# A change to a kernel

A Trainium2 kernel in Tile. Each change is traced through the code before it is run; then its result is given, and at the end why.

## The inputs

From the reference program:

~~~python
kernel_name = 'mk_conv_preact_d4_conv_nchw256_9f6c7f'
~~~

The reference program's inputs, by name, type and shape:

~~~text
x: float32 [4, 256, 64, 64]
L0_conv_conv_w: float32 [256, 256]
L0_conv_bn1_g: float32 [256]
L0_conv_bn1_b: float32 [256]
L0_conv_bn1_m: float32 [256]
L0_conv_bn1_v: float32 [256]
L0_conv_dw_w: float32 [256, 1, 3, 3]
L0_conv_dw_b: float32 [256]
L0_conv_dwbn_g: float32 [256]
L0_conv_dwbn_b: float32 [256]
L0_conv_dwbn_m: float32 [256]
L0_conv_dwbn_v: float32 [256]
L0_conv_off_w: float32 [72, 256]
L0_conv_off_b: float32 [72]
L0_conv_mask_w: float32 [36, 256]
L0_conv_mask_b: float32 [36]
L0_conv_inproj_w: float32 [256, 256]
L0_conv_inproj_b: float32 [256]
L0_conv_outproj_w: float32 [256, 256]
L0_conv_outproj_b: float32 [256]
L0_conv_bn2_g: float32 [256]
L0_conv_bn2_b: float32 [256]
L0_conv_bn2_m: float32 [256]
L0_conv_bn2_v: float32 [256]
L0_conv_se_down_w: float32 [64, 256]
L0_conv_se_down_b: float32 [64]
L0_conv_se_up_w: float32 [256, 64]
L0_conv_se_up_b: float32 [256]
L0_conv_fc1_w: float32 [1024, 256]
L0_conv_fc1_b: float32 [1024]
L0_conv_fc2_w: float32 [256, 1024]
L0_conv_fc2_b: float32 [256]
L1_conv_qkv_w: float32 [768, 256, 1, 1]
L1_conv_qkv_bn_scale: float32 [768]
L1_conv_qkv_bn_bias: float32 [768]
L1_conv_agg_dw_w: float32 [768, 1, 5, 5]
L1_conv_agg_dw_b: float32 [768]
L1_conv_agg_pw_w: float32 [768, 1, 1, 1]
L1_conv_agg_pw_b: float32 [768]
L1_conv_proj_w: float32 [256, 512, 1, 1]
L1_conv_proj_bn_scale: float32 [256]
L1_conv_proj_bn_bias: float32 [256]
L2_conv_weights: float32 [589824, 1]
L3_conv_theta_w: float32 [128, 256]
L3_conv_theta_b: float32 [128]
L3_conv_phi_w: float32 [128, 256]
L3_conv_phi_b: float32 [128]
L3_conv_g_w: float32 [128, 256]
L3_conv_g_b: float32 [128]
L3_conv_wz_w: float32 [256, 128]
L3_conv_wz_b: float32 [256]
~~~

## The kernel

This version passes the check below. Parts that the changes do not touch are left out, as marked.

~~~python
from contextlib import ExitStack
from functools import partial
from itertools import cycle
import concourse.bass as bass
import concourse.tile as tile
from concourse import mybir
from concourse.masks import make_identity
F32 = mybir.dt.float32
I32 = mybir.dt.int32
AF = mybir.ActivationFunctionType
ALU = mybir.AluOpType
AX = mybir.AxisListType
PSUM = bass.MemoryType.PSUM
DRAM = bass.MemoryType.DRAM
P = 128
N, C, H, W = 4, 256, 64, 64
HW = H * W
KT = C // P
NB = HW // 512
NT = HW // P
G, PT = 4, 9
Q = G * PT
CT = 8
NCH = NT // CT
RP, WR, UR, BR = 14, 4, 2, 16
RS, BP = RP * PT, RP * BR
BLOCKS = [(p0, min(BP, HW - p0)) for p0 in range(0, HW, BP)]
OB = 16
TY, TX = H + 2, W + 3
LEADS = 12, 14, 16, 18
SLOPE = 0.01
CONVOLVE, OFFSETS, BINARY = NB * 9 + 26, 60, 62
FEED = NB * 40 + 8
LINEAR, LAST = 930, 620
STEPS = 900
CONV, SECOND = NB * 22.5 + 11, 555
EPS_BN = 1e-5
EPS_GN = 1e-5
EPS_ATT = 1e-5
VEC = {}
# ... lines 41 to 50 left out
NVEC = _at
ROWS = {"inproj_b": (0, C), "offmask_b": (C, 3 * Q), "g_b": (C + 3 * Q, P)}
NROWS = C + 3 * Q + P
CON = {"bd": (0, P), "oh": (P, 16), "bx": (P + 16, Q), "by": (P + 16 + Q, CT * Q),
       "gi": (P + 16 + Q + CT * Q, Q), "sel": (P + 16 + 2 * Q + CT * Q, 4 * P),
       "own": (P + 16 + 2 * Q + CT * Q + 4 * P, OB)}
NCON = P + 16 + 2 * Q + CT * Q + 4 * P + OB
class Net:
    def __init__(self, ctx, tc, a, out):
        self.tc, self.nc, self.a, self.out, self.kept = tc, tc.nc, a, out, []
        e = ctx.enter_context
        self.cp = e(tc.tile_pool(name="const", bufs=1, side="left"))
        self.ps1 = e(tc.tile_pool(name="ps1", bufs=1, space=PSUM))
        self.mm = e(tc.tile_pool(name="mm", bufs=3, space=PSUM))
        self.banks, self.alone = cycle(["mm"]), False
        self.dp = e(tc.tile_pool(name="scratch", bufs=1, space=DRAM))
    def ps(self, name="ps"):
        tag = next(self.banks)
        return (self.mm if tag == "mm" else self.ps1).tile([P, 512], F32, name=name, tag=tag)
    def long(self):
        return self.ps1.tile([P, 512], F32, name="ps", tag=next(self.idle)) if self.alone else self.ps()
    def rsqrt(self, pool, v, eps, cols, name):
        nc = self.nc
        ve = pool.tile([P, cols], F32, name=name + "_ve")
        nc.vector.tensor_scalar(ve, v, eps, None, ALU.add)
        r = pool.tile([P, cols], F32, name=name + "_r")
        nc.scalar.activation(r, ve, AF.Sqrt)
        nc.vector.reciprocal(r, r)
        t = pool.tile([P, cols], F32, name=name + "_t")
# ... lines 80 to 84 left out
    def stats(self, st, x, b):
        for k in range(KT):
            self.nc.vector.bn_stats(st[:, k, b, :], x[:, k])
    def groupnorm(self, pool, st, name):
        nc = self.nc
        mv = pool.tile([P, KT, 2], F32, name=name + "_mv")
# ... lines 91 to 95 left out
        mg = pool.tile([P, KT], F32, name=name + "_mg")
        nc.vector.tensor_copy(mg, pg[:, 0:KT])
        d = pool.tile([P, KT], F32, name=name + "_d")
# ... lines 99 to 105 left out
        bi = pool.tile([P, KT], F32, name=name + "_bi")
# ... lines 107 to 109 left out
    def folded(self, pool, out, w, sc, bi, name):
        nc = self.nc
        n = w.shape[2] // P
        ps = self.ps(name + "_pb")
        for m in range(n):
            for k in range(KT):
                nc.tensor.matmul(ps[:, m:m + 1], w[:, k, m * P:(m + 1) * P], bi[:, k:k + 1], start=k == 0, stop=k == KT - 1)
        add = pool.tile([P, n], F32, name=name + "_add")
        nc.vector.tensor_copy(add, ps[:, 0:n])
        for k in range(KT):
            nc.scalar.activation(out[:, k], w[:, k], AF.Identity, scale=sc[:, k:k + 1])
        return add
    def block(self, pool, src, b, name, **more):
        t = pool.tile([P, KT, 512], F32, name=name, **more)
        self.nc.sync.dma_start(t, src[:, :, b * 512:(b + 1) * 512])
        return t
    def vec(self, name, i=0, n=1):
        at = VEC[name][0] + i
        return self.v[:, at:at + n]
    def con(self, name):
        at, n = CON[name]
        return self.cn[:, at:at + n]
    def row(self, name):
        at, n = ROWS[name]
        return self.rows[:, at:at + n]
    def leaky(self, pool, out, ps, bias, low):
        nc = self.nc
        t = pool.tile([P, 512], F32, name="lk")
        nc.scalar.activation(t, ps, AF.Identity, bias=low, scale=SLOPE)
        nc.vector.scalar_tensor_tensor(out, ps, bias, t, ALU.add, ALU.max)
    def depthwise(self, acc, src, w, k, rows, cols, r0, bias=None, step=lambda cost: cost, out=None):
        nc = self.nc
        for t in range(k * k):
# ... lines 143 to 149 left out
            else:
                nc.vector.tensor_scalar(acc, s, wt, None, ALU.mult)
            if self.alone or t % 3 == 2 or t == k * k - 1:
                yield step(1.3 if self.alone else 3.9)
    def products(self, pool, acc, src, w, k, rows, cols, r0, bias, step):
        nc = self.nc
        for t in range(k * k):
            s = src[:, r0 + t // k:r0 + t // k + rows, t % k:t % k + cols]
            if t:
                m = pool.tile([P, rows, cols], F32, name="m", tag="product", bufs=3)
                nc.scalar.activation(m, s, AF.Copy, scale=w[:, t:t + 1])
                nc.gpsimd.tensor_tensor(acc, acc, m, ALU.add)
            else:
                nc.scalar.activation(acc, s, AF.Identity, bias=bias, scale=w[:, t:t + 1])
            yield step(0.5)
    def setup(self):
        nc, cp, a = self.nc, self.cp, self.a
        self.v = cp.tile([P, NVEC], F32, name="vec")
        nc.sync.dma_start(self.v, a["vec"])
        self.cn = cp.tile([P, NCON], F32, name="con")
        nc.sync.dma_start(self.cn, a["con"])
        self.rows = cp.tile([P, NROWS], F32, name="rows")
        nc.sync.dma_start(self.rows, a["rows"])
        self.ow = cp.tile([P, G, C], F32, name="ow")
        nc.sync.dma_start(self.ow, a["outproj_wT"])
        self.ident = cp.tile([P, P], F32, name="ident")
        make_identity(nc, self.ident)
        self.ones = cp.tile([P, P], F32, name="ones")
        nc.vector.memset(self.ones, 1.0)
        self.bd8 = cp.tile([P, P], F32, name="bd8")
# ... lines 180 to 182 left out
        sh = cp.tile([P, 6], F32, name="bn_sh")
# ... lines 184 to 193 left out
        self.low1 = cp.tile([P, 8], F32, name="low1")
        nc.vector.tensor_scalar(self.low1, self.vec("fc1_b", n=8), SLOPE, None, ALU.mult)
        self.b5 = cp.tile([P, 6], F32, name="b5")
        nc.vector.tensor_tensor(self.b5, self.vec("agg_dw_b", n=6), self.vec("agg_pw_w", n=6), ALU.mult)
        nc.vector.tensor_tensor(self.b5, self.b5, self.vec("agg_pw_b", n=6), ALU.add)
        self.zero = cp.tile([P, TX * 2], F32, name="zero")
# ... lines 200 to 210 left out
    def binarise(self):
        nc = self.nc
        parts = [(k, slice(t, t + 3)) for k in range(KT) for t in range(0, 9, 3)]
        with self.tc.tile_pool(name="bin", bufs=1, side="left") as sp, \
                self.tc.tile_pool(name="bin2", bufs=2, side="left") as bp:
            def real(part):
                k, t = part
                w = bp.tile([P, 3, C], F32, name="w")
                nc.sync.dma_start(w, self.a["w2T"][:, k, t])
                return w
            sums = sp.tile([P, 6, C], F32, name="sums")
            for i, part in enumerate(parts):
                w = real(part)
                yield 1
                t = bp.tile([P, 3, C], F32, name="t")
# ... lines 226 to 231 left out
            scale = sp.tile([P, C], F32, name="scale")
            nc.scalar.activation(scale, ps[:, 0:C], AF.Copy, scale=1.0 / (C * 9))
            yield 2
            for part in parts:
                w = real(part)
                yield 1
                t = bp.tile([P, 3, C], F32, name="t")
                s = bp.tile([P, 3, C], F32, name="s")
# ... lines 240 to 247 left out
                u = bp.tile([P, 4, C], F32, name="u")
# ... lines 249 to 256 left out
    def weights(self, pool):
        nc = self.nc
        w = {}
        for key, name, n in (("cw", "conv_wT", C), ("iw", "inproj_wT", C), ("mw", "offmask_wT", 3 * Q)):
            w[key] = pool.tile([P, KT, n], F32, name=key)
            nc.sync.dma_start(w[key], self.a[name])
        ps = self.ps()
        for m in range(KT):
            dg = pool.tile([P, P], F32, name=f"dg{m}")
            nc.vector.tensor_scalar(dg, self.ident, self.inv[:, m:m + 1], None, ALU.mult)
            nc.tensor.matmul(ps[:, m * P:(m + 1) * P], self.ones, dg, start=True, stop=True)
        for k in range(KT):
            nc.vector.tensor_tensor(w["cw"][:, k], w["cw"][:, k], ps[:, 0:C], ALU.mult)
        return w
    def convolve(self, n, w, sp, bp, pads, used):
        nc, a = self.nc, self.a
        src = a["x"][n].rearrange("(k p) s -> p k s", p=P)
        st = sp.tile([P, KT, NB, 6], F32, name="st")
# ... lines 275 to 277 left out
        for b in range(NB):
            xs.append(self.block(bp, src, b, "x", bufs=NB))
            self.stats(st, xs[b], b)
            yield 1.5
        sc, bi = yield from self.groupnorm(sp, st, "g0")
        cw = sp.tile([P, KT, C], F32, name="cwf")
        sh = self.folded(sp, cw, w["cw"], sc, bi, "g0")
        nc.vector.tensor_tensor(sh, sh, self.sh[:, 0:KT], ALU.add)
        low = sp.tile([P, KT], F32, name="low")
# ... lines 287 to 297 left out
        yield 2
        new = lambda c: self.padded(bp, KT, 18, 1, c, bufs=3)
        rw = lambda v: v.rearrange("p (r w) -> p r w", w=W)
        later, now = {}, 0
        def after(lag, f, *args):
            later.setdefault(now + lag, []).append(partial(f, *args))
        def write(to, v):
            if n:
                nc.sync.dma_start(to, v)
            else:
                self.kept.append((to, v))
        def convolved(b, x, yb, m):
            ps = self.ps1.tile([P, 512], F32, name="cv", tag="vk")
            for k in range(KT):
                nc.tensor.matmul(ps, cw[:, k, m * P:(m + 1) * P], x[:, k], start=k == 0, stop=k == KT - 1)
            t = bp.tile([P, 512], F32, name="lk")
            after(1, lambda: nc.scalar.activation(t, ps, AF.Identity, bias=low[:, m:m + 1], scale=SLOPE))
            after(1, lambda: nc.vector.scalar_tensor_tensor(yb[:, m], ps, sh[:, m:m + 1], t, ALU.add, ALU.max))
            after(2, spread, b, yb, m)
        def spread(b, yb, m):
            self.spread({c: p[:, m] for c, p in own.items()}, rw(yb[:, m]), b, 1)
            if m:
                write(self.y_d[n][:, :, b * 512:(b + 1) * 512], yb)
                c, h = divmod(b, 2)
                for ready in [c - 1] * (b > 0 and not h) + [c] * (b == NB - 1):
                    pads.append((n, ready, own.pop(ready)))
        def projected(b, x, yb, xo, j2):
            ps = self.ps().rearrange("p (j o) -> p j o", o=C)
            for j in range(2):
                at = (2 * j2 + j) * P
                for k in range(KT):
                    nc.tensor.matmul(ps[:, j], yb[:, k, at:at + P], w["iw"][:, k], start=k == 0, stop=k == KT - 1)
            after(1, added, b, x, yb, xo, j2, ps)
        def added(b, x, yb, xo, j2, ps):
            nc.vector.tensor_tensor(xo[:, 2 * j2:2 * j2 + 2, :], ps,
                                    self.row("inproj_b").unsqueeze(1).to_broadcast([P, 2, C]), ALU.add)
            nc.vector.scalar_tensor_tensor(x[:, j2], yb[:, j2], self.vec("fc2_b", j2), x[:, j2], ALU.add, ALU.add)
            if not j2:
                return
            write(self.xy_d[n][:, :, b * 512:(b + 1) * 512], x)
            for r in range(2):
                for s in range(2):
                    for j in range(4):
                        yi = 8 * b + 2 * j + r + 1 - s
                        nc.sync.dma_start(
                            tab[:, yi, 1:W + 1, s, :].rearrange("g x c -> x g c"),
                            xo[r * 64:(r + 1) * 64, j, :].rearrange("p (g c) -> p g c", g=G))
        def steps():
            last = None
            for b in range(NB + 1):
                if b < NB:
                    x = xs[b]
                    yb = bp.tile([P, KT, 512], F32, name="yc", bufs=3)
                for m in range(KT):
                    if b < NB:
                        if not m and (not b or b % 2 and b // 2 + 1 < NCH):
                            need[now + 1] = (b + 1) // 2
                        convolved(b, x, yb, m)
                    yield 2
                    if last:
                        if not m:
                            xo = bp.tile([P, 4, C], F32, name="xo")
# ... lines 360 to 363 left out
        for cost in steps():
            yield cost
            now += 1
            if now in need:
                while len(own) + len(pads) - len(used) > 2:
                    yield 0
                own[need[now]] = new(need[now])
            for f in later.pop(now, ()):
                f()
    def shifts(self, first, last, mw, bp, pads, used):
        for i in range(first, last):
            while i >= len(pads):
                yield 0
            yield from self.offsets(*pads[i], mw, bp, used)
    def padded(self, pool, k, rows, pad, c, name="pad", **more):
        t = pool.tile([P, k, rows, W + 2 * pad], F32, name=name, **more)
        edges = [t[:, :, :, 0:pad], t[:, :, :, W + pad:]]
        edges += [t[:, :, 0:pad, pad:W + pad]] * (c == 0) + [t[:, :, rows - pad:, pad:W + pad]] * (c == NCH - 1)
        for v in edges:
            self.nc.vector.memset(v, 0.0)
        return t
    def spread(self, pads, v, b, pad, first=None):
        nc = self.nc
        c, h = divmod(b, 2)
        own = pads[c][:, pad + 8 * h:pad + 8 * h + 8, pad:W + pad]
        if first:
            first(own)
        else:
            nc.scalar.copy(own, v)
        if h and c + 1 < NCH:
            nc.scalar.copy(pads[c + 1][:, 0:pad, pad:W + pad], (own if first else v)[:, 8 - pad:8])
        if c and not h:
            nc.scalar.copy(pads[c - 1][:, 16 + pad:, pad:W + pad], (own if first else v)[:, 0:pad])
    def offsets(self, n, c, y, mw, bp, used):
        nc = self.nc
        t = bp.tile([P, KT, 1024], F32, name="t", bufs=1)
        for k in range(KT):
            acc = self.ps1.tile([P, 16, W], F32, name="agg", tag="agg")
            yield from self.depthwise(acc, y[:, k], self.w3[:, k], 3, 16, W, 0, bias=self.sh[:, 2 + k:3 + k])
            yield 2
            nc.scalar.activation(t[:, k], acc.rearrange("p r w -> p (r w)"), AF.Identity, scale=SLOPE)
            yield 2
            nc.vector.tensor_tensor(t[:, k], acc.rearrange("p r w -> p (r w)"), t[:, k], ALU.max)
            yield 3
        used.append(c)
        off = bp.tile([P, CT, 2 * Q], F32, name="off")
        ml = bp.tile([P, CT, Q], F32, name="ml")
        for h in range(2):
# ... lines 412 to 419 left out
            yield 3
        yield from self.coordinates(bp, n, c, off, ml)
    def coordinates(self, bp, n, c, off, ml):
        nc = self.nc
        M = CT * Q
        loc = bp.tile([P, 2, M], F32, name="loc")
        o4 = off.rearrange("p t (q d) -> p t q d", d=2)
        tq = lambda v: v.rearrange("p (t q) -> p t q", q=Q)
        nc.vector.tensor_tensor(tq(loc[:, 0]), o4[:, :, :, 0],
                                self.con("bx").unsqueeze(1).to_broadcast([P, CT, Q]), ALU.add)
        nc.vector.scalar_tensor_tensor(tq(loc[:, 1]), o4[:, :, :, 1], float(2 * CT * c), tq(self.con("by")), ALU.add, ALU.add)
        nc.vector.tensor_scalar(loc, loc, -1.0, float(W), ALU.max, ALU.min)
        li = bp.tile([P, 2, M], I32, name="li")
        nc.vector.tensor_copy(li, loc)
        f0 = bp.tile([P, 2, M], F32, name="f0")
        nc.vector.tensor_copy(f0, li)
        gt = bp.tile([P, 2, M], F32, name="gt")
# ... lines 437 to 441 left out
        t1 = bp.tile([P, M], F32, name="t1")
        nc.vector.scalar_tensor_tensor(t1, f0[:, 1], float(TX), f0[:, 0], ALU.mult, ALU.add)
        sd = bp.tile([P, CT, PT, G * 5], F32, name="sd")
        gq = lambda v: v.rearrange("p (t g q) -> p t g q", g=G, q=PT)
        nc.vector.tensor_tensor(
            sd.bitcast(I32)[:, :, :, 0:G].rearrange("p t q g -> p t g q"), gq(t1),
# ... lines 448 to 450 left out
        mx = bp.tile([P, CT * G], F32, name="mx")
        bc = lambda v: v.unsqueeze(2).to_broadcast([P, CT * G, PT])
        nc.vector.tensor_reduce(mx, mg, AX.X, ALU.max)
        nc.vector.tensor_tensor(mg, mg, bc(mx), ALU.subtract)
# ... lines 455 to 462 left out
        for xt, wx in ((0, w0[:, 0]), (1, loc[:, 0])):
            ax = bp.tile([P, M], F32, name="ax")
# ... lines 465 to 471 left out
    def sample(self, n, ssum):
        nc, sp = self.nc, self.sp
        table = self.tab[n].rearrange("g y x s c -> (g y x) (s c)")
        blocks, images, at, dp, dT, po, later = {}, {}, {}, {}, {}, {}, {}
        def halves(name):
            t = self.ps1.tile([P, 2, 256], F32, name=name, tag=name)
            return cycle([t[:, 0], t[:, 1]])
        accs, dps = halves("acc"), halves("dp")
        def load(b):
            p0, np_ = BLOCKS[b]
            whole, part = np_ // RP, np_ % RP
            nr = whole + (part > 0)
            sl = sp.tile([P, BR, G * 5], F32, name="sl")
            rows = self.s_d[n][p0 * PT:p0 * PT + nr * RS, :].rearrange("(r p) f -> p r f", p=RS)
            more = self.s_d[n][p0 * PT + RS:p0 * PT + (nr + 1) * RS, :].rearrange("(r p) f -> p r f", p=RS)
            nc.sync.dma_start(sl[0:RS, 0:nr], rows)
            nc.sync.dma_start(sl[RS:P, 0:nr], more[0:P - RS])
            rounds = [(r, RP) for r in range(whole)] + [(whole, part)] * (part > 0)
            blocks[b] = sl, rounds
        def weigh(b, r):
            sl, rounds = blocks[b]
            nu = min(WR, len(rounds) - r)
            wm = self.gp.tile([P, WR, 4 * G, OB], F32, name="wm")
            sh = [P, nu, 4 * G, OB]
            nc.vector.tensor_tensor(
                wm[:, 0:nu], self.con("own").unsqueeze(1).unsqueeze(1).to_broadcast(sh),
                sl[:, r:r + nu, G:].unsqueeze(3).to_broadcast(sh), ALU.mult)
            return wm
        def gathered(sl, wm, acc, r):
            r4, acc = r % WR, acc[:, r % UR * P:(r % UR + 1) * P]
            g = self.gp.tile([P, G, 256], F32, name="g", bufs=7)
            for i in range(G):
                nc.gpsimd.indirect_dma_start(
                    out=g[:, i, :], out_offset=None, in_=table,
                    in_offset=bass.IndirectOffsetOnAxis(ap=sl.bitcast(I32)[:, r, i:i + 1], axis=0))
            for x in range(2):
                for i in range(G):
                    nc.tensor.matmul(acc[32 * i:32 * i + 32, :], wm[:, r4, 4 * i + 2 * x:4 * i + 2 * x + 2, :],
                                     g[:, i, x * P:(x + 1) * P], start=x == 0, stop=x == 1)
        def moved(acc, nu, u):
            at[u] = sp.tile([P, UR, P], F32, name="at")
            nc.scalar.copy(at[u].rearrange("p v c -> p (v c)")[:, 0:nu * P], acc[:, 0:nu * P])
        def turned(nu, u):
            dp[u] = next(dps).rearrange("p (v g s o) -> p v g s o", v=UR, g=G, s=2)
            for v in range(nu):
                nc.tensor.transpose(dp[u][:, v].rearrange("p g s o -> p (g s o)"), at[u][:, v], self.ident)
        def spread(unit, b, u):
            if b not in dT:
                p0, np_ = BLOCKS[b]
                dT[b] = sp.tile([P, G, BP], F32, name="dT", bufs=1)
                images[b] = sp.tile([P, KT, BP], F32, name="yb")
                nc.sync.dma_start(images[b][:, :, 0:np_], self.y_d[n][:, :, p0:p0 + np_])
            full = sum(1 for _, m in unit if m == RP)
            for v0, v1, m in ((0, full, RP), (full, len(unit), unit[-1][1])):
                for s in range(2):
                    if v0 < v1:
# ... lines 528 to 532 left out
        def project(b, m):
            np_ = BLOCKS[b][1]
            po[m] = self.ps("po")
            for k in range(G):
                nc.tensor.matmul(po[m][:, 0:np_], self.ow[:, k, m * P:(m + 1) * P], dT[b][:, k, 0:np_], start=k == 0, stop=k == G - 1)
        def add(b, m):
            ym = images[b][:, m, 0:BLOCKS[b][1]]
            nc.vector.tensor_tensor(ym, po[m][:, 0:BLOCKS[b][1]], ym, ALU.add)
        def finish(b, m):
            p0, np_ = BLOCKS[b]
            ym = images[b][:, m, 0:np_]
            nc.scalar.activation(ym, ym, AF.Identity, bias=self.sh[:, 4 + m:5 + m],
                                 scale=self.inv[:, 4 + m:5 + m], accum_out=ssum[:, m, b:b + 1])
            if m == KT - 1:
                nc.sync.dma_start(self.x2_d[n][:, :, p0:p0 + np_], images[b][:, :, 0:np_])
# ... lines 548 to 550 left out
        for i, (b, r) in enumerate(order):
            for f in later.pop(i, ()):
                f()
            sl, rounds = blocks[b]
            if r % UR == 0:
                acc = next(accs)
            gathered(sl, wm, acc, r)
            if r == 0 and b + 1 < len(BLOCKS):
                load(b + 1)
            ends = r + 1 == len(rounds)
            if r % WR == 0:
                if r + WR < len(rounds):
                    nxt = weigh(b, r + WR)
                elif b + 1 < len(BLOCKS):
                    nxt = weigh(b + 1, 0)
            if r % UR == UR - 1 or ends:
                unit = rounds[r - r % UR:r + 1]
                todo = [partial(moved, acc, len(unit), i), partial(turned, len(unit), i), partial(spread, unit, b, i)]
                todo = list(enumerate(todo, i + 1))
                if ends:
                    todo += [(i + 4 + m + j, partial(f, b, m)) for m in range(KT) for j, f in enumerate((project, add, finish))]
                for j, f in todo:
                    later.setdefault(j, []).append(f)
            if r % WR == WR - 1 or ends:
                wm = nxt
            yield 1
        for i in sorted(later):
            for f in later[i]:
                f()
    def feedforward(self, n, ssum, st):
        nc, tc, a = self.nc, self.tc, self.a
        with tc.tile_pool(name=f"fa{n}", bufs=1, side="right") as sp, \
                tc.tile_pool(name=f"fb{n}", bufs=2, side="right") as bp:
            f1 = sp.tile([P, KT, 4 * C], F32, name="f1")
            nc.sync.dma_start(f1, a["fc1_wT"])
            f2 = sp.tile([P, 4 * KT, C], F32, name="f2")
            nc.sync.dma_start(f2, a["fc2_wT"])
            sd = sp.tile([P, KT, 64], F32, name="sd")
            nc.sync.dma_start(sd, a["se_down_wT"])
            su = sp.tile([64, C], F32, name="su")
            nc.sync.dma_start(su, a["se_up_wT"])
            mean = sp.tile([P, KT], F32, name="mean")
# ... lines 593 to 597 left out
            dn = sp.tile([64, 1], F32, name="dn")
            nc.scalar.activation(dn, ps[0:64, 0:1], AF.Relu, bias=self.vec("se_down_b")[0:64])
            yield 2
            ex = sp.tile([P, KT], F32, name="ex")
# ... lines 602 to 608 left out
            for b in range(NB):
                x2 = self.block(bp, self.x2_d[n], b, "x2f")
                xy = self.block(bp, self.xy_d[n], b, "xyf")
                hm = bp.tile([P, 4 * KT, 512], F32, name="hm", bufs=1)
# ... lines 613 to 627 left out
    def layer1(self, n, st, st2):
        nc, tc, a = self.nc, self.tc, self.a
        rw = lambda v: v.rearrange("p (r w) -> p r w", w=W)
        fl = lambda v: v.rearrange("p r w -> p (r w)")
        with tc.tile_pool(name=f"la{n}", bufs=1, side="right") as sp, \
                tc.tile_pool(name=f"lb{n}", bufs=2, side="right") as bp:
            qw = sp.tile([P, KT, 3 * C], F32, name="qw")
            nc.sync.dma_start(qw, a["qkv_wT"])
            pw = sp.tile([P, 4, C], F32, name="pw")
            nc.sync.dma_start(pw, a["proj_wT"])
            sc, bi = yield from self.groupnorm(sp, st, "g1")
            qb = self.folded(sp, qw, qw, sc, bi, "g1")
            nc.vector.tensor_tensor(qb, qb, self.vec("qkv_s", n=6), ALU.mult)
            nc.vector.tensor_tensor(qb, qb, self.vec("qkv_b", n=6), ALU.add)
            yield 6
            ln = sp.tile([P, 4, P], F32, name="ln")
            ld = sp.tile([P, 4, 64], F32, name="ld")
            nc.vector.memset(ld, 0.0)
            later, count, aside = [], 0, None
            room = lambda bufs, more=1: bufs + more * self.alone
            def step(cost, chains=False):
                nonlocal count
                count += chains
                if later and (not self.alone or count % 2 or not chains):
                    later.pop(0)()
                if chains:
                    if count % 8 == 6 if self.alone else count in LEADS:
                        next(made, None)
                    if count % 2 and aside:
                        next(aside, None)
                return cost
            sums = self.ps1.tile([P, 2, 2, P], F32, name="vk", tag="vk")
            ks = [sp.tile([P, 2, NB], F32, name=f"ks{t}") for t in range(2)]
            ready = []
            def rows():
                for t, tiles in enumerate(((2, 4), (3, 5), (0, 1))):
                    new = lambda c: [self.padded(bp, 1, 20, 2, c, f"pad{i}", bufs=room(3, 2)) for i in range(2)]
                    pads = {0: new(0)}
                    for b in range(NB):
                        c, h = divmod(b, 2)
                        x = self.block(bp, self.x3_d[n], b, "xr")
                        if h and c + 1 < NCH:
                            pads[c + 1] = new(c + 1)
                        got = []
                        for i, m in enumerate(tiles):
                            ps = self.ps()
                            for k in range(KT):
                                nc.tensor.matmul(ps, qw[:, k, m * P:(m + 1) * P], x[:, k], start=k == 0, stop=k == KT - 1)
                            bn = {"bias": qb[:, m:m + 1], "scale": self.vec("qkv_s", m)}
                            dst = {j: p[i][:, 0] for j, p in pads.items()}
                            if t < 2:
                                v = bp.tile([P, 512], F32, name="v", tag=f"v{i}")
                                added = {} if i else {"accum_out": ks[t][:, 0, b:b + 1]}
                                nc.scalar.activation(v, ps, AF.Relu, **bn, **added)
                                self.spread(dst, rw(v), b, 2)
                                got.append(v)
                            else:
                                self.spread(dst, None, b, 2, lambda own: nc.scalar.activation(own, rw(ps), AF.Relu, **bn))
                            if i:
                                if got:
                                    outer(t, 0, *got, t == 0 and b == 0, False)
                                for j in [c - 1] * (b > 0 and not h) + [c] * (b == NB - 1):
                                    ready.append((t, tiles, j, [p[:, 0] for p in pads.pop(j)]))
                            yield
            def aggregate(pd, i, name, done, relu=True, **more):
                acc = self.ps1.tile([P, 16, W], F32, name="agg", tag="agg")
                out = bp.tile([P, 16, W], F32, name=name, tag="ag", bufs=3)
                yield from self.depthwise(acc, pd, self.w5[:, i], 5, 16, W, 0, bias=self.b5[:, i:i + 1],
                                          step=lambda cost: step(cost, True), out=out)
                end(out, done, relu, **more)
            def products(pd, i, name, done, relu=True, **more):
                out = bp.tile([P, 16, W], F32, name=name, tag="av2", bufs=3)
                yield from self.products(bp, out, pd, self.w5[:, i], 5, 16, W, 0, self.b5[:, i:i + 1], lambda cost: cost)
                end(out, done, relu, **more)
            def end(out, done, relu, **more):
                if relu:
                    later.append(lambda: nc.scalar.activation(out, out, AF.Relu, **more))
                done(out)
            def outer(t, kind, kv, vv, first, last):
                at = [slice(i, i + 256) for i in range(0, kv.shape[1], 256)]
                kts = []
                def turned(cs):
                    pt = self.ps("pt").rearrange("p (s j c) -> p s j c", s=2, j=2)
                    for j in range(2):
                        nc.tensor.transpose(pt[:, 0, j], kv[:, cs][:, j * P:(j + 1) * P], self.ident)
                        nc.tensor.transpose(pt[:, 1, j], vv[:, cs][:, j * P:(j + 1) * P], self.ident)
                    kts.append(bp.tile([P, 2, 2, P], F32, name="kt", tag="kt", bufs=4))
                    nc.scalar.copy(kts[-1], pt)
                def added(i):
                    for j in range(2):
                        nc.tensor.matmul(sums[:, t, kind], kts[i][:, 0, j], kts[i][:, 1, j],
                                         start=first and i + j == 0, stop=last and i + 1 == len(at) and j == 1,
                                         skip_group_check=True)
                def both(i):
                    if i < len(at):
                        turned(at[i])
                    if i:
                        added(i - 1)
                later.extend(partial(both, i) for i in range(len(at) + 1))
            def summed(t):
                for kind in range(2):
                    j = 2 * kind + t
                    nc.vector.tensor_tensor(ln[:, j], sums[:, t, kind], self.con("bd"), ALU.mult)
                    kk = sp.tile([P, 1], F32, name=f"kk{j}")
                    nc.vector.tensor_reduce(kk, ks[t][:, kind, 0:(NB, NCH)[kind]], AX.X, ALU.add)
                    nc.vector.tensor_scalar(ld[:, j, 16 * j:16 * j + 16], self.con("oh"), kk, None, ALU.mult)
            def output(c, qp, aq):
                qh = [[q[:, 2 + 8 * h:10 + 8 * h, 2:W + 2] for q in qp] + [v[:, 8 * h:8 * h + 8, :] for v in aq] for h in range(2)]
                rd, xv, ot = [], [], {}
                def dens():
                    pd = self.ps("den")
                    for h in range(2):
                        for j in range(4):
                            nc.tensor.matmul(pd[64 * h:64 * h + 64], ld[:, j], qh[h][j], start=j == 0, stop=j == 3)
                    rd.append(bp.tile([P, 512], F32, name="rd", tag="v1"))
                    nc.vector.tensor_scalar(rd[0], pd, EPS_ATT, None, ALU.add)
                    nc.vector.reciprocal(rd[0], rd[0])
                def head(h, j):
                    if not j:
                        xv.append(self.block(bp, self.x3_d[n], 2 * c + h, "xq", bufs=1))
                    pn = self.ps("num")
                    nc.tensor.matmul(pn, ln[:, j], qh[h][j], start=True, stop=True)
                    hs = slice(64 * h, 64 * h + 64)
                    pb = self.ps("rden")
                    nc.tensor.matmul(pb, self.con("sel")[hs, j * P:(j + 1) * P], rd[0][hs], start=True, stop=True)
                    ot[h, j] = bp.tile([P, 512], F32, name="ot", tag="kt", bufs=4)
                    nc.scalar.copy(ot[h, j], pn)
                    nc.vector.tensor_tensor(ot[h, j], ot[h, j], pb, ALU.mult)
                def proj(h, m):
                    b, x = 2 * c + h, xv[h]
                    ps = self.ps()
                    for j in range(4):
                        nc.tensor.matmul(ps, pw[:, j, m * P:(m + 1) * P], ot[h, j], start=j == 0, stop=j == 3)
                    r = bp.tile([P, 512], F32, name="pr", tag="v0")
                    nc.scalar.activation(r, ps, AF.Relu, bias=self.vec("proj_b", m), scale=self.vec("proj_s", m))
                    nc.vector.tensor_tensor(x[:, m], x[:, m], r, ALU.add)
                    if m == KT - 1:
                        self.stats(st2, x, b)
                        nc.sync.dma_start(self.x4_d[n][:, :, b * 512:(b + 1) * 512], x)
                later.append(dens)
                for h in range(2):
                    later.extend([partial(head, h, j) for j in range(4)] + [partial(proj, h, m) for m in range(KT)])
            def chains():
                for _ in range(3 * NCH):
                    while not ready:
                        next(made)
                        yield None
                    t, tiles, c, pd = ready.pop(0)
                    got = {}
                    def done(i, v, t=t, c=c, pd=pd, got=got):
                        got[i] = v
                        if len(got) < 2:
                            return
                        if t == 2:
                            return output(c, pd, [got[0], got[1]])
                        outer(t, 1, fl(got[0]), fl(got[1]), False, c == NCH - 1)
                        if c == NCH - 1:
                            later.append(partial(summed, t))
                    for i, m in enumerate(tiles):
                        more = {} if t == 2 or i else {"accum_out": ks[t][:, 1, c:c + 1]}
                        yield pd[i], m, ("ak", "av")[i], partial(done, i), t == 2 or not i, more
            made, number = rows(), 0
            if self.alone:
                for _ in range(8):
                    next(made)
                    yield step(1)
            every = chains()
            def chain():
                while not (args := next(every)):
                    yield step(3)
                return args
            while number < 6 * NCH:
                count = 0 if not self.alone and number % 2 == 0 else count
                *args, more = yield from chain()
                if self.alone:
                    *slow, smore = yield from chain()
                    aside = products(*slow, **smore)
                    yield from aggregate(*args, **more)
                    *args, more = yield from chain()
                    yield from aggregate(*args, **more)
                    while next(aside, None):
                        pass
                    number += 3
                else:
                    yield from aggregate(*args, **more)
                    number += 1
            while later:
                yield step(4)
    def layer2(self, n, st, st3, side="left"):
        nc, tc = self.nc, self.tc
        with tc.tile_pool(name=f"ca{n}", bufs=1, side=side) as sp, \
                tc.tile_pool(name=f"cb{n}", bufs=2, side=side) as bp:
            w = sp.tile([P, KT, 3, 4, C], F32, name="w2")
            nc.sync.dma_start(w, self.w2_d)
            sc, bi = yield from self.groupnorm(sp, st, "g2")
            add = lambda out, a, b, op=ALU.add: (nc.gpsimd if self.alone else nc.vector).tensor_tensor(out, a, b, op)
            def normed(b):
                lo, hi = max(8 * b - 1, 0), min(8 * b + 9, H)
                xp = bp.tile([P, KT, 10, W + 2], F32, name="xp", bufs=1)
                for v in [xp[:, :, :, 0:1], xp[:, :, :, W + 1:]] + [xp[:, :, 0:1, 1:W + 1]] * (b == 0) \
                        + [xp[:, :, 9:10, 1:W + 1]] * (b == NB - 1):
                    nc.vector.memset(v, 0.0)
                for k in range(KT):
                    v = xp[:, k, lo - 8 * b + 1:hi - 8 * b + 1, 1:W + 1]
                    nc.sync.dma_start(v, self.x4_d[n][:, k, lo * W:hi * W].rearrange("p (r w) -> p r w", w=W))
                    nc.scalar.activation(v, v, AF.Identity, bias=bi[:, k:k + 1], scale=sc[:, k:k + 1])
                d = xp.rearrange("p k r (x d) -> p k r x d", d=2)
                return [d[:, :, :, c // 2:c // 2 + W // 2, c % 2] for c in range(4)]
            def parts(d):
                v = bp.tile([P, 4, KT, 10, W // 2], F32, name="xd")
                add(v[:, 0], d[0], d[2], ALU.subtract)
                add(v[:, 1], d[1], d[3], ALU.subtract)
                yield
                add(v[:, 2], d[1], d[2])
                add(v[:, 3], d[2], d[1], ALU.subtract)
                yield v
            def leave(b, m, half, ps, xv):
                y = xv[:, m].rearrange("p (q d) -> p d q", d=2)
                if not half:
                    nc.vector.tensor_tensor(y, y, ps, ALU.add)
                    return
                nc.vector.tensor_tensor(y, y, ps[:, 0:1].to_broadcast([P, 2, 256]), ALU.add)
                nc.vector.tensor_tensor(y[:, 0], y[:, 0], ps[:, 1], ALU.add)
                nc.vector.tensor_tensor(y[:, 1], y[:, 1], ps[:, 1], ALU.subtract)
                if m == KT - 1:
                    self.stats(st3, xv, b)
                    nc.sync.dma_start(self.x5_d[n][:, :, b * 512:(b + 1) * 512], xv)
            before, made = [], []
            for d in parts(normed(0)):
                yield 2
            for b in range(NB):
                v, xv = d, self.block(bp, self.x4_d[n], b, "x4")
                ahead = iter(())
                for m in range(KT):
                    for half in range(2):
                        ps = self.long().rearrange("p (e q) -> p e q", e=2)
                        for i in range(12):
# ... lines 865 to 867 left out
                            if i % 3 == 2:
                                if before and (i > 2 or not self.alone):
                                    before.pop()()
                                if i == 5 and b + 1 < NB:
                                    if not (m or half):
                                        ahead = parts(normed(b + 1))
                                    elif half:
                                        d = next(ahead)
                                yield 1.4
                        before.append(partial(leave, b, m, half, ps, xv))
            before.pop()()
    def layer3(self, n, st, wide=False):
        nc, tc, a = self.nc, self.tc, self.a
        M = HW // 4
        with tc.tile_pool(name=f"na{n}", bufs=1, side="left") as sp, \
                tc.tile_pool(name=f"nb{n}", bufs=2, side="left") as bp:
            tw = sp.tile([P, KT, P], F32, name="tw")
            nc.sync.dma_start(tw, a["theta_wT"])
            fw = sp.tile([P, KT, P], F32, name="fw")
            nc.sync.dma_start(fw, a["phi_wT"])
            gw = sp.tile([P, KT, P], F32, name="gw")
            nc.sync.dma_start(gw, a["g_wT"])
            ww = sp.tile([P, C], F32, name="ww")
            nc.sync.dma_start(ww, a["wz_wT"])
            sc, bi = yield from self.groupnorm(sp, st, "g3")
            sc1 = sp.tile([P, KT], F32, name="sc1")
            nc.vector.tensor_scalar(sc1, sc, 1.0, None, ALU.add)
            bi1 = sp.tile([P, KT], F32, name="bi1")
            nc.vector.tensor_tensor(bi1, bi, self.vec("wz_b", n=2), ALU.add)
            bb = sp.tile([P, KT, P], F32, name="bb")
# ... lines 898 to 901 left out
            gb = sp.tile([P, P], F32, name="gb")
# ... lines 903 to 910 left out
            th = sp.tile([P, HW], F32, name="th")
            ph = sp.tile([P, M], F32, name="ph")
            gt = sp.tile([P, 8, P], F32, name="gt")
            for b in range(NB):
# ... lines 915 to 919 left out
                m1 = bp.tile([P, KT, 256], F32, name="m1", tag="pe")
# ... lines 921 to 923 left out
                xq = bp.tile([P, KT, P], F32, name="xq", tag="m2")
# ... lines 925 to 936 left out
            for b in range(NB):
                m2 = bp.tile([P, 512], F32, name="m2")
                for j in range(4):
                    if not wide:
                        s = [self.ps("s") for _ in range(2)]
                    elif j % 2:
                        s = self.ps1.tile([P, 2, 512], F32, name="s", tag="agg")
                        s = [s[:, i] for i in range(2)]
                    else:
                        s = [self.ps1.tile([P, 512], F32, name="s", tag=tag) for tag in ("acc", "dp")]
                    mx = bp.tile([P, 3], F32, name="mx3")
# ... lines 948 to 952 left out
                    pe = bp.tile([P, M], F32, name="pe")
                    den = bp.tile([P, 3], F32, name="den3")
# ... lines 955 to 959 left out
                    pT = bp.tile([P, 8, P], F32, name="pT")
# ... lines 961 to 978 left out
    def run(self):
        self.setup()
        tile = lambda name, shape: self.cp.tile(shape, F32, name=name)
        ssum = [tile(f"ssum{n}", [P, KT, len(BLOCKS)]) for n in range(N)]
        st = {i: [tile(f"st{i}{n}", [P, KT, NB, 6]) for n in range(2)] for i in (1, 2, 3)}
        feed = lambda n: self.feedforward(n, ssum[n], st[1][n % 2])
        linear = lambda n: self.layer1(n, st[1][n % 2], st[2][n % 2])
        conv = lambda n, side="left": self.layer2(n, st[2][n % 2], st[3][n % 2], side)
        pooled = lambda n, wide=False: self.layer3(n, st[3][n % 2], wide)
        def second(n):
            yield from conv(n)
            yield from pooled(n)
        def beside(steps, number, *works):
            spent, open_ = [0] * len(works), set(range(len(works)))
            def advance(share):
                for j in sorted(open_):
                    work, total, lo, hi = works[j]
                    while j in open_ and lo <= share and spent[j] < total * (share - lo) / (hi - lo) or share >= hi:
                        cost = next(work, None)
                        if cost is None:
                            open_.discard(j)
                        if not cost:
                            break
                        spent[j] += cost
            for i, _ in enumerate(steps, 1):
                advance(i / number)
            while any(works[j][3] <= 1 for j in open_):
                advance(1)
        rounds = sum(-(-n_ // RP) for _, n_ in BLOCKS)
        E = mybir.EngineType
        ordered = lambda: self.tc.manual_schedule(engines={E.PE, E.DVE, E.Activation, E.Pool})
        behind = lambda n: [(feed(n), FEED, 0, 0.2), (linear(n), LINEAR, 0.2, 1)]
        with self.tc.tile_pool(name="gather", bufs=2, side="left") as self.gp, \
                self.tc.tile_pool(name="samp", bufs=2, side="left") as self.sp:
            with self.tc.tile_pool(name="pw", bufs=1, side="right") as wp, \
                    self.tc.tile_pool(name="pa", bufs=1, side="right") as sp, \
                    self.tc.tile_pool(name="pb", bufs=2, side="right") as bp:
                w = self.weights(wp)
                pads, used = [], []
                convolved = (y for i in range(1, N) for y in self.convolve(i, w, sp, bp, pads, used))
                shifted = lambda first, last: (self.shifts(first, last, w["mw"], bp, pads, used), (last - first) * OFFSETS)
                beside(range(64), 64, (self.convolve(0, w, sp, bp, pads, used), CONVOLVE, 0, 1), (*shifted(0, 1), 0.3, 1))
                with ordered():
                    beside(self.sample(0, ssum[0]), rounds, (convolved, (N - 1) * CONVOLVE, 0, 0.96), (*shifted(1, N * NCH), 0, 1))
            with ordered():
                beside(self.sample(1, ssum[1]), rounds, (self.binarise(), BINARY, 0, 0.2), *behind(0))
                for n in range(2, N):
                    beside(self.sample(n, ssum[n]), rounds, *behind(n - 1), (second(n - 2), SECOND, 0.2, 0.9))
        self.idle, self.alone = cycle(["acc", "dp"]), True
        rest = second(N - 2)
        with ordered():
# ... lines 1030 to 1032 left out
        for _ in pooled(N - 1, True):
            pass
def build(tc, a, out):
    with ExitStack() as ctx:
        Net(ctx, tc, a, out).run()
def arrays(x, **w):
# ... lines 1039 to 1041 left out
    def lhsT(m):
        o, i = m.shape
        return asc(m.T.reshape(i // P, P, o).transpose(1, 0, 2))
    def cols(v):
        return v.reshape(-1, P).T
    perm = np.arange(3 * C).reshape(32, 3, 8).transpose(1, 0, 2).ravel()
    bn = ("bn1", "dwbn", "bn2")
# ... lines 1049 to 1074 left out
    }
    rows = np.concatenate([w[l0 + "inproj_b"], w[l0 + "off_b"], w[l0 + "mask_b"], w[l3 + "g_b"]])
    return {
        "x": asc(x.reshape(x.shape[0], C, HW)),
        "vec": asc(np.concatenate([vec[k] for k in VEC], 1)),
        "con": asc(np.concatenate([con[k] for k in CON], 1).astype(np.float32)),
        "rows": asc(np.broadcast_to(rows, (P, NROWS))),
        "conv_wT": lhsT(w[l0 + "conv_w"]),
        "inproj_wT": lhsT(w[l0 + "inproj_w"]),
        "offmask_wT": lhsT(np.concatenate([w[l0 + "off_w"], w[l0 + "mask_w"]])),
        "outproj_wT": asc(np.tile(w[l0 + "outproj_w"].T.reshape(G, 64, C).transpose(1, 0, 2), (2, 1, 1))),
# ... lines 1086 to 1097 left out
def kernel(**inputs):
    import numpy as np
    import concourse.bacc as bacc
    from concourse.bass_utils import run_bass_kernel_spmd
    sent = arrays(**{k: np.asarray(v) for k, v in inputs.items()})
    nc = bacc.Bacc("TRN2", target_bir_lowering=False, num_devices=1)
    a = {k: nc.dram_tensor(f"in_{k}", v.shape, mybir.dt.from_np(v.dtype), kind="ExternalInput").ap()
         for k, v in sent.items()}
    out = nc.dram_tensor("out", (N, C, HW), F32, kind="ExternalOutput").ap()
    with tile.TileContext(nc) as tc:
        build(tc, a, out)
    r = run_bass_kernel_spmd(nc, [{f"in_{k}": v for k, v in sent.items()}], core_ids=[0])
    return r.results[0]["out"].reshape(N, C, H, W)
~~~

## The check

Each version is built for the chip and then run in the instruction-level simulator with its race detector on. The run must end, and the outputs must be finite and agree with the reference within bounds. A version can fail by a data race, a semaphore race, a deadlock, NaN or inf, wrong values, a read of memory that it has not written, or a refusal by the build. The simulator fills memory that was never written with NaN and refuses most reads of bytes that still belong to an earlier tile. Tile gives a tile its slot at its first write; tiles of one tag take their slots in the order in which the code first writes them, while other ready work may be reordered; a deadlock over slots is found when the kernel is built.

## Change 1, to the kernel above

~~~diff
--- before.py
+++ after.py
@@ -643,19 +643,27 @@
             ln = sp.tile([P, 4, P], F32, name="ln")
             ld = sp.tile([P, 4, 64], F32, name="ld")
             nc.vector.memset(ld, 0.0)
-            later, count, aside = [], 0, None
+            later, count, due, taken, rowed, aside = [], 0, 0, 0, 0, iter(())
             room = lambda bufs, more=1: bufs + more * self.alone
             def step(cost, chains=False):
-                nonlocal count
+                nonlocal count, due
                 count += chains
-                if later and (not self.alone or count % 2 or not chains):
+                if later and (not self.alone or count % 2 or not chains or len(later) > 8):
                     later.pop(0)()
-                if chains:
-                    if count % 8 == 6 if self.alone else count in LEADS:
-                        next(made, None)
-                    if count % 2 and aside:
+                if chains and self.alone:
+                    if rowed < 8 + 2 * taken:
+                        lead()
+                    due += 0.65
+                    if due >= 1:
+                        due -= 1
                         next(aside, None)
+                elif chains and count in LEADS:
+                    lead()
                 return cost
+            def lead():
+                nonlocal rowed
+                rowed += 1
+                next(made, None)
             sums = self.ps1.tile([P, 2, 2, P], F32, name="vk", tag="vk")
             ks = [sp.tile([P, 2, NB], F32, name=f"ks{t}") for t in range(2)]
             ready = []
@@ -770,7 +778,7 @@
             def chains():
                 for _ in range(3 * NCH):
                     while not ready:
-                        next(made)
+                        lead()
                         yield None
                     t, tiles, c, pd = ready.pop(0)
                     got = {}
@@ -780,37 +788,40 @@
                             return
                         if t == 2:
                             return output(c, pd, [got[0], got[1]])
-                        outer(t, 1, fl(got[0]), fl(got[1]), False, c == NCH - 1)
-                        if c == NCH - 1:
+                        whole[t] += 1
+                        outer(t, 1, fl(got[0]), fl(got[1]), False, whole[t] == NCH)
+                        if whole[t] == NCH:
                             later.append(partial(summed, t))
                     for i, m in enumerate(tiles):
                         more = {} if t == 2 or i else {"accum_out": ks[t][:, 1, c:c + 1]}
                         yield pd[i], m, ("ak", "av")[i], partial(done, i), t == 2 or not i, more
-            made, number = rows(), 0
+            def slow():
+                nonlocal taken
+                while taken < 6 * NCH - 2:
+                    if args := next(every):
+                        taken += 1
+                        *args, more = args
+                        yield from products(*args, **more)
+                    else:
+                        yield
+            made, whole = rows(), [0, 0]
+            every = chains()
             if self.alone:
                 for _ in range(8):
-                    next(made)
+                    lead()
                     yield step(1)
-            every = chains()
-            def chain():
-                while not (args := next(every)):
+                aside = slow()
+            while taken < 6 * NCH:
+                args = next(every)
+                if not args:
                     yield step(3)
-                return args
-            while number < 6 * NCH:
-                count = 0 if not self.alone and number % 2 == 0 else count
-                *args, more = yield from chain()
-                if self.alone:
-                    *slow, smore = yield from chain()
-                    aside = products(*slow, **smore)
-                    yield from aggregate(*args, **more)
-                    *args, more = yield from chain()
-                    yield from aggregate(*args, **more)
-                    while next(aside, None):
-                        pass
-                    number += 3
-                else:
-                    yield from aggregate(*args, **more)
-                    number += 1
+                    continue
+                *args, more = args
+                count = 0 if not self.alone and taken % 2 == 0 else count
+                taken += 1
+                yield from aggregate(*args, **more)
+            for _ in aside:
+                yield step(1)
             while later:
                 yield step(4)
     def layer2(self, n, st, st3, side="left"):
~~~

### Trace

1. Hunks in order.
- Hunk 1, layer1 state and `step`: `aside` becomes `iter(())`. `due`, `taken` and `rowed` are new. When alone, rows are led on every step while `rowed < 8 + 2 * taken`, `aside` advances at 0.65 per step, and `later` also pops when longer than 8. A new `lead()` wraps `next(made, None)`. This moves the writes of tags `v0`, `v1`, `pad0`, `pad1` and `mm`.
- Hunk 2: `chains` calls `lead()`.
- Hunk 3: the last-chunk test becomes `whole[t] == NCH`. `slow()` feeds `products` from the shared `every`, and the main loop counts `taken`. Tags `ag`, `av2` and `kt` are affected.

2. Names and generators. `slow` declares `nonlocal taken`, `lead` declares `nonlocal rowed`, and `step` declares `nonlocal count, due`. `whole` and `every` are set before the first `next`.
Could a generator be re-entered? `step` is called from `depthwise` or from the main loop, never from inside `every` or `made`. `next(aside)` goes through `slow`, `every` and `lead` to `made`, each idle at that moment. The final `for _ in aside` calls `step(1)` with `chains=False`, which skips `next(aside)`. No re-entry.

3. The non-alone path. `elif chains and count in LEADS: lead()` is the old condition. `taken` takes the place of `number`, and it is tested for evenness before its increment. `aside` is empty, so the trailing loop does nothing. Layers 0 to 2 behave as before.

4. `whole[t]`. The count stays right even if chunks were to finish out of order. `stop` and `summed` follow the fourth completed pair of `t`, with NCH = 32/8 = 4. The `kind` 0 row items are queued before the last chunk becomes ready, so they precede `summed` in the FIFO. This closes at `whole[t] += 1`.

5. Pad slots, `room(3, 2)` = 5 when alone. `rows()` has its `yield` inside `for i, m`, so one lead is half a block: 16 leads per `t`, 48 in all. Pad pairs are created at leads 1, 3, 7, 11, 17, 19, 23, 27 and so on. The sixth pair, at lead 19, needs `rowed` = 18 < 8 + 2·taken, so taken ≥ 6, and it reuses the slots of chunk 0 (chains 0 and 1). With two chains in progress, these have long finished. Lead 35 needs taken ≥ 14 and reuses the slots of chains 8 and 9. The margin holds there too.

6. `v0` and `v1`: `v = bp.tile([P, 512], F32, name="v", tag=f"v{i}")`, with `bufs=2` from `lb{n}`. Each is written by ACT. It is last read by the PE transposes in `both(0)` and `both(1)` of `outer`, which has two slices of 256 and so three `later` items per block.
Question: is the block two back always transposed, in code order, before a new `v` is written? Write a, b, c, d, e, f for the items of blocks 0 to 5.

7. The prelude, 8 leads with an unconditional pop after each (`not chains`).
- Lead 2 adds a0–a2, pop a0. Lead 3, pop a1. Lead 4 adds b0–b2, pop a2. Lead 5 writes v0(2), with a0 and a1 done; pop b0.
- Lead 6 adds c0–c2, pop b1. Lead 7 writes v0(3), with b0 and b1 done; pop b2. Lead 8 adds d0–d2, pop c0.
- Left in the queue: c1 c2 d0 d1 d2. `rowed` is 8. The prelude is sound.

8. The first aggregate when alone, with `taken` = 1 and the gate at 10.
- Step 1: odd, pop c1. 8 < 10, so lead 9 writes v0(4). Block 2 was read by c0 and c1, so that is fine. `due` is 0.65.
- Step 2: even, 4 items, no pop. Lead 10 writes v1(4) and adds e0–e2. `due` reaches 1.3, so `next(aside)` runs: `slow` takes chain 1, `taken` = 2, gate 12.
- Step 3: odd, pop c2. 10 < 12, so lead 11 (block 5, i = 0) issues matmuls into a `self.ps()` tile and the ACT write of v0(5).
- At that moment d0 and d1, the only transposes of v0(3), are still queued, and v0(3) and v0(4) hold both slots.
- Step 4: even, 6 items, no pop. Lead 12 issues another `self.ps()` tile and the write of v1(5), then adds f0–f2, making 9 items.
- Step 5: pop d0. Step 6: 8 items, not above 8, even, no pop. Step 7: pop d1.

9. Does a write ahead of its slot's last reader necessarily hang? ACT waits at v0(5) for PE, and PE could still reach d0 and d1, so a late reader alone is not a cycle. The PSUM slots have to be followed.
`self.mm` has `bufs=3`, and the printed `self.banks` is `cycle(["mm"])`. The `mm` tiles in code order are:
- ps of lead 11, read by the ACT write of v0(5);
- ps of lead 12, read by the ACT write of v1(5);
- `pt` of d0, read by `nc.scalar.copy(kts[-1], pt)`, which ACT issues after both;
- `pt` of d1, which needs one of these three slots back.

10. Closing the cycle. v0(5) waits for v0(3), whose last reader is the d1 transposes. d1's `pt` waits for an `mm` slot. The slots of leads 11 and 12 are freed only by the v0(5) and v1(5) activations. v1(5) in turn needs v1(3), which d1 also reads. d0's `pt` is freed by an ACT copy standing behind v0(5).
Can ACT take that copy first? `ordered()` is `manual_schedule` over PE, DVE, Activation and Pool, and the Trainium skill's PSUM page gives ScalarE's queue as strict FIFO. Nothing in the cycle can move first.
In the old code a lead came only at `count % 8 == 6`, with four pops between leads, so d0 and d1 preceded it.

11. Unseen lines. Lines 1030–1032 of `run`, which start the alone layer1, are left out, as is part of `depthwise`. The printed tail sets `self.idle` to `acc` and `dp` and `self.alone`; no printed line widens `self.banks`. The printed one-step-per-tap yield in `depthwise` is what the count uses. Other work interleaved from `second(N - 2)` that uses `mm` would only take more slots.

12. Remaining places. The Pool add in `products` uses only SBUF operands, in line with the skill's rule that GpSimd cannot reach PSUM. The accumulators `ks[t][:, 1, c:c + 1]` are written once per chunk, in either order. The `ag` and `av2` rings of three come under pressure only after step 7 of the first aggregate, so they cannot be met earlier.

13. Weighing. Names, generators, pads and `whole` hold. The row gate lets leads 9 to 12 run on four consecutive steps with only two pops, which puts v0(5) ahead of the transposes that free its slot, and three `mm` banks cannot bridge the gap. The cycle is fixed by code order, so the forecast is a slot deadlock found when the kernel is built. The remaining doubt is whether unseen lines give `ps` more banks.

Verdict before the run: it deadlocks (chance of passing: 14 in 100).

### Result

The version deadlocked.

~~~text
DeadlockException: Deadlock detected!
Tile x4_48137 (needed by I-48138, InstDMACopy from kernel.py::124) is waiting for a slot of tag 'x4' (without tag= or offset=, a tile's tag is its name) of pool 'cb2' (bufs=2); all of that tag's slots are held by x4_47645, x4_47946.
Tile xq_50709 (needed by I-50710, InstDMACopy from kernel.py::124) is waiting for a slot of tag 'xq' (without tag= or offset=, a tile's tag is its name) of pool 'lb3' (bufs=1); all of that tag's slots are held by xq_50587.
Tile xp_47972 (needed by I-47975, InstDMACopy from kernel.py::843) is waiting for a slot of tag 'xp' (without tag= or offset=, a tile's tag is its name) of pool 'cb2' (bufs=1); all of that tag's slots are held by xp_47678.
Tile v_47824 (needed by I-47825, InstActivation from kernel.py::689) is waiting for a slot of tag 'v0' of pool 'lb3' (bufs=2); all of that tag's slots are held by v_47743, v_47784.
Tile xr_48306 (needed by I-48307, InstDMACopy from kernel.py::124) is waiting for a slot of tag 'xr' (without tag= or offset=, a tile's tag is its name) of pool 'lb3' (bufs=2); all of that tag's slots are held by xr_48039, xr_48185.
Tile pt_47859 (needed by I-47860, InstMatmult from kernel.py::720) is waiting for a slot of tag 'mm' of pool 'mm' (bufs=3); all of that tag's slots are held by ps_47821, ps_47829, pt_47843.
If the tiles on a line above must be live at the same time, raise bufs= for their tag or give some of them another tag.
  line 1118, in kernel: with tile.TileContext(nc) as tc:
~~~

## Trying a fix

Steps 8 to 10 found this fault. The message's v_47824 is the `v0` write of lead 11, held by v_47743 and v_47784; pt_47859 waits for `mm`, held by ps_47821, ps_47829 and pt_47843. The v0 write must follow the queued transposes that read the slot's old tile.

~~~diff
--- before.py
+++ after.py
@@ -667,5 +667,8 @@
             sums = self.ps1.tile([P, 2, 2, P], F32, name="vk", tag="vk")
             ks = [sp.tile([P, 2, NB], F32, name=f"ks{t}") for t in range(2)]
-            ready = []
+            ready, held = [], []
+            def until(item):
+                while item in later:
+                    later.pop(0)()
             def rows():
                 for t, tiles in enumerate(((2, 4), (3, 5), (0, 1))):
@@ -677,4 +680,6 @@
                         if h and c + 1 < NCH:
                             pads[c + 1] = new(c + 1)
+                        if t < 2 and len(held) > 1:
+                            until(held.pop(0))
                         got = []
                         for i, m in enumerate(tiles):
@@ -695,8 +700,11 @@
                                 if got:
                                     outer(t, 0, *got, t == 0 and b == 0, False)
+                                    held.append(later[-2])
                                 for j in [c - 1] * (b > 0 and not h) + [c] * (b == NB - 1):
                                     ready.append((t, tiles, j, [p[:, 0] for p in pads.pop(j)]))
                             yield
             def aggregate(pd, i, name, done, relu=True, **more):
+                while self.alone and later:
+                    later.pop(0)()
                 acc = self.ps1.tile([P, 16, W], F32, name="agg", tag="agg")
                 out = bp.tile([P, 16, W], F32, name=name, tag="ag", bufs=3)
~~~

`later[-2]` is `both(1)`, the last reader of a block's `v0` and `v1`; flushing through it before block b + 2 keeps both rings in code order, before any new `mm` tile is taken. The flush at each alone `aggregate` gives `ag` the same order for completed pairs. No tile is added and no queued item enters a generator. The risk is a pair whose slow half outlasts three `ag` tiles, or an unseen line of `depthwise`; it looks small. Chance of passing: 80 in 100.

The patched version passed the check.

The patched version passed; it was not run on a chip. By the code, the flush in `aggregate` removes the reported cycle: at the start of the first alone `aggregate`, before lead 9, it issues d0 and d1, so they precede the `ps` tile and the `v0` write of block 5, and at lead 11 the `until(held.pop(0))` fence finds d1 already issued. The full flush in `aggregate` adds more order than the message asks for: it issues at once all items still queued when an alone `aggregate` starts, where change 1 spread them over the steps. Neither the fence nor the flush was run alone, so the run does not show whether the flush is needed. The flush cannot cover an `ag` tile whose pair is unfinished.

## Why change 1 failed

The deciding rule comes from code and message: a slot returns only after its tile's last reader, and here that reader needs a bank held behind the waiting write. Under `manual_schedule`, which lists PE and Activation, no instruction of the region overtakes another of the region on those two engines. Before the change, `count % 8 == 6` put four pops between such leads.

On a chip. The build stops while the instructions are being ordered, so no program exists and nothing reaches a chip.

The trace in hindsight. Steps 8 to 10 decided it, and the message bears them out. The pop and lead counts of steps 7 and 8 recount correctly.

Step 10 is false in "a lead came only at `count % 8 == 6`": the old `chains` also ran `next(made)` under `while not ready`, and eight leads came in the prelude. The four pops between `count % 8 == 6` leads are right. Step 3 says "Layers 0 to 2" where the code has `layer1` of images 0 to 2, the ones run while `self.alone` is false.

Steps 8 and 11 rested on partly unseen `depthwise` and `run` lines. The result settles the open doubt about more banks: `mm` had three slots, all full. The patched version keeps the new row gate and the `slow` chain.

To carry over. When a change lets a producer run ahead of a queue of deferred readers, count pops against leads by hand and look for ring slots whose last reader comes in code order after the write that reuses them. Such a late reader is not yet a deadlock. It becomes one when the reader cannot run before that write, because it stands behind it on an engine kept in order or needs a slot, such as a PSUM bank, that only work at or behind that write frees. Issuing the reader first removes the question.
